# Rescheduling the attention stage: split constant initialisation, computed pacing of the first-pass logits, and a new order of work on Pool, SP and PE

A Trainium2 kernel in raw Bass, reviewed for correctness before it was run.

## The reference

~~~python
import numpy as np
import jax
import jax.numpy as jnp
def _softmax(x, axis=-1):
    return jax.nn.softmax(x, axis=axis)
def _gelu(x):
    return jax.nn.gelu(x, approximate=True)
def _silu(x):
    return jax.nn.silu(x)
def _sigmoid(x):
    return jax.nn.sigmoid(x)
def _layernorm(x, axis=-1, eps=1e-05):
    m = jnp.mean(x, axis=axis, keepdims=True)
    v = jnp.var(x, axis=axis, keepdims=True)
    return (x - m) / jnp.sqrt(v + eps)
def _scatter_add(tgt, idx, src, axis=0):
    return tgt.at[idx].add(src)
def _segment_sum(src, seg, n):
    return jax.ops.segment_sum(src, seg, n)
kernel_name = 'mk_seq_preln_d1_jaxref_r8_d5e567'
def setup_inputs(seed: int=0):
    np.random.seed(seed)
    _w = jnp.asarray
    def _L0_attn_setup():
        import jax, jax.numpy as jnp
        import numpy as np
        H = 16
        G = 16
        R = 4
        WIN = 64
        NEG = -1000000000.0
        key = jax.random.key(seed)
        ks = jax.random.split(key, 9)
        dm, D = (128, 128 // H)
        s = 0.02
        return {'x': jax.random.normal(ks[0], (1, 256, dm), dtype=jnp.float32), 'Wq': jax.random.normal(ks[1], (dm, dm), dtype=jnp.float32) * s, 'Wk': jax.random.normal(ks[2], (dm, dm), dtype=jnp.float32) * s, 'Wv': jax.random.normal(ks[3], (dm, dm), dtype=jnp.float32) * s, 'Wo': jax.random.normal(ks[4], (dm, dm), dtype=jnp.float32) * s, 'Wck': jax.random.normal(ks[5], (G * D, D), dtype=jnp.float32) * s, 'Wcv': jax.random.normal(ks[6], (G * D, D), dtype=jnp.float32) * s, 'Wg': jax.random.normal(ks[7], (D, 3), dtype=jnp.float32) * s, 'bg': jnp.zeros((3,), dtype=jnp.float32)}
    _L0_attn_in = _L0_attn_setup()
    def _L0_ffn_setup():
        import jax, jax.numpy as jnp
        import numpy as np
        D = 128
        F = 128
        E = 8
        K = 2
        B, T = (2, 256)
        def _moe_forward(x, router_w, w1, w2, shared_gate_up, shared_down, shared_gate_w):
            b, t, d = x.shape
            xf = x.reshape(-1, d)
            n = xf.shape[0]
            logits = xf @ router_w
            probs = jax.nn.softmax(logits, axis=-1)
            topw, topi = jax.lax.top_k(probs, K)
            combine = jnp.zeros((n, E), dtype=probs.dtype).at[jnp.arange(n)[:, None], topi].add(topw)
            h = jax.nn.silu(jnp.einsum('nd,edf->nef', xf, w1))
            ye = jnp.einsum('nef,efd->ned', h, w2)
            routed = jnp.einsum('ne,ned->nd', combine, ye)
            gu = xf @ shared_gate_up
            gate, up = (gu[:, :F], gu[:, F:])
            shared = jax.nn.silu(gate) * up @ shared_down
            shared = jax.nn.sigmoid(xf @ shared_gate_w) * shared
            return (routed + shared).reshape(b, t, d)
        key = jax.random.key(seed)
        ks = jax.random.split(key, 7)
        std = 0.02
        x = jax.random.normal(ks[0], (B, T, D), dtype=jnp.float32)
        router_w = jax.random.normal(ks[1], (D, E), dtype=jnp.float32) * std
        w1 = jax.random.normal(ks[2], (E, D, F), dtype=jnp.float32) * std
        w2 = jax.random.normal(ks[3], (E, F, D), dtype=jnp.float32) * std
        shared_gate_up = jax.random.normal(ks[4], (D, 2 * F), dtype=jnp.float32) * std
        shared_down = jax.random.normal(ks[5], (F, D), dtype=jnp.float32) * std
        shared_gate_w = jax.random.normal(ks[6], (D, 1), dtype=jnp.float32) * std
        return {'x': x, 'router_w': router_w, 'w1': w1, 'w2': w2, 'shared_gate_up': shared_gate_up, 'shared_down': shared_down, 'shared_gate_w': shared_gate_w}
    _L0_ffn_in = _L0_ffn_setup()
    _d = {'L0_attn_x': _L0_attn_in['x'], 'L0_attn_Wq': _L0_attn_in['Wq'], 'L0_attn_Wk': _L0_attn_in['Wk'], 'L0_attn_Wv': _L0_attn_in['Wv'], 'L0_attn_Wo': _L0_attn_in['Wo'], 'L0_attn_Wck': _L0_attn_in['Wck'], 'L0_attn_Wcv': _L0_attn_in['Wcv'], 'L0_attn_Wg': _L0_attn_in['Wg'], 'L0_attn_bg': _L0_attn_in['bg'], 'L0_ffn_router_w': _L0_ffn_in['router_w'], 'L0_ffn_w1': _L0_ffn_in['w1'], 'L0_ffn_w2': _L0_ffn_in['w2'], 'L0_ffn_shared_gate_up': _L0_ffn_in['shared_gate_up'], 'L0_ffn_shared_down': _L0_ffn_in['shared_down'], 'L0_ffn_shared_gate_w': _L0_ffn_in['shared_gate_w']}
    _x0 = _d['L0_attn_x']
    _d['L0_attn_x'] = jax.random.normal(jax.random.fold_in(jax.random.key(seed), 1), (4, 1024, 128), dtype=_x0.dtype)
    del _x0
    return _d
def reference(L0_attn_x, L0_attn_Wq, L0_attn_Wk, L0_attn_Wv, L0_attn_Wo, L0_attn_Wck, L0_attn_Wcv, L0_attn_Wg, L0_attn_bg, L0_ffn_router_w, L0_ffn_w1, L0_ffn_w2, L0_ffn_shared_gate_up, L0_ffn_shared_down, L0_ffn_shared_gate_w):
    def _L0_attn_ref(x, Wq, Wk, Wv, Wo, Wck, Wcv, Wg, bg):
        import jax, jax.numpy as jnp
        import numpy as np
        H = 16
        G = 16
        R = 4
        WIN = 64
        NEG = -1000000000.0
        B, T, dm = x.shape
        D = dm // H
        scale = float(np.sqrt(D))
        def split_heads(y):
            return y.reshape(B, T, H, D).transpose(0, 2, 1, 3)
        q = split_heads(x @ Wq)
        k = split_heads(x @ Wk)
        v = split_heads(x @ Wv)
        pad = -T % G
        T_pad = T + pad
        k_pad = jnp.pad(k, ((0, 0), (0, 0), (0, pad), (0, 0)))
        v_pad = jnp.pad(v, ((0, 0), (0, 0), (0, pad), (0, 0)))
        nb = T_pad // G
        k_c = k_pad.reshape(B, H, nb, G * D) @ Wck
        v_c = v_pad.reshape(B, H, nb, G * D) @ Wcv
        pos = jnp.arange(T)
        blk_end = (jnp.arange(nb) + 1) * G
        c_ok = pos[:, None] >= blk_end[None, :]
        s_b = jnp.einsum('bhtd,bhnd->bhtn', q, k_c) / scale
        logits_c = jnp.where(c_ok, s_b, NEG)
        out_c = jnp.einsum('bhtn,bhnd->bhtd', jax.nn.softmax(logits_c, axis=-1), v_c)
        out_c = out_c * jnp.any(c_ok, axis=-1)[:, None].astype(out_c.dtype)
        r_eff = min(R, nb)
        _, top_idx = jax.lax.top_k(logits_c, r_eff)
        tok = (top_idx[..., None] * G + jnp.arange(G)).reshape(B, H, T, r_eff * G)
        tok = jnp.clip(tok, 0, T_pad - 1)
        bi = jnp.arange(B)[:, None, None, None]
        hi = jnp.arange(H)[None, :, None, None]
        k_s = k_pad[bi, hi, tok]
        v_s = v_pad[bi, hi, tok]
        allowed = tok <= pos[None, None, :, None]
        logits_s = jnp.where(allowed, jnp.einsum('bhtd,bhtnd->bhtn', q, k_s) / scale, NEG)
        out_s = jnp.einsum('bhtn,bhtnd->bhtd', jax.nn.softmax(logits_s, axis=-1), v_s)
        out_s = out_s * jnp.any(allowed, axis=-1)[..., None].astype(out_s.dtype)
        wmask = (jnp.abs(pos[:, None] - pos[None, :]) <= WIN // 2) & (pos[:, None] >= pos[None, :])
        logits_l = jnp.where(wmask, jnp.einsum('bhtd,bhsd->bhts', q, k) / scale, NEG)
        out_l = jnp.einsum('bhts,bhsd->bhtd', jax.nn.softmax(logits_l, axis=-1), v)
        gates = jax.nn.softmax(q.mean(axis=1) @ Wg + bg, axis=-1)
        def merge(o):
            return o.transpose(0, 2, 1, 3).reshape(B, T, dm)
        out = gates[..., 0:1] * merge(out_c) + gates[..., 1:2] * merge(out_s) + gates[..., 2:3] * merge(out_l)
        return out @ Wo
    def _L0_ffn_ref(x, router_w, w1, w2, shared_gate_up, shared_down, shared_gate_w):
        import jax, jax.numpy as jnp
        import numpy as np
        D = 128
        F = 128
        E = 8
        K = 2
        B, T = (2, 256)
        def _moe_forward(x, router_w, w1, w2, shared_gate_up, shared_down, shared_gate_w):
            b, t, d = x.shape
            xf = x.reshape(-1, d)
            n = xf.shape[0]
            logits = xf @ router_w
            probs = jax.nn.softmax(logits, axis=-1)
            topw, topi = jax.lax.top_k(probs, K)
            combine = jnp.zeros((n, E), dtype=probs.dtype).at[jnp.arange(n)[:, None], topi].add(topw)
            h = jax.nn.silu(jnp.einsum('nd,edf->nef', xf, w1))
            ye = jnp.einsum('nef,efd->ned', h, w2)
            routed = jnp.einsum('ne,ned->nd', combine, ye)
            gu = xf @ shared_gate_up
            gate, up = (gu[:, :F], gu[:, F:])
            shared = jax.nn.silu(gate) * up @ shared_down
            shared = jax.nn.sigmoid(xf @ shared_gate_w) * shared
            return (routed + shared).reshape(b, t, d)
        return _moe_forward(x, router_w, w1, w2, shared_gate_up, shared_down, shared_gate_w)
    x = L0_attn_x
    x = x + _L0_attn_ref(_layernorm(x, axis=-1), L0_attn_Wq, L0_attn_Wk, L0_attn_Wv, L0_attn_Wo, L0_attn_Wck, L0_attn_Wcv, L0_attn_Wg, L0_attn_bg)
    x = x + _L0_ffn_ref(_layernorm(x, axis=-1), L0_ffn_router_w, L0_ffn_w1, L0_ffn_w2, L0_ffn_shared_gate_up, L0_ffn_shared_down, L0_ffn_shared_gate_w)
    return x
_drawn_inputs = setup_inputs
def setup_inputs(seed=0):
    import zlib
    import numpy as np
    out = dict(_drawn_inputs(seed))
    spreads = {'L0_attn_bg': (0.0, 0.8)}
    factors = {'L0_attn_Wq': 8.0,
     'L0_attn_Wk': 8.0,
     'L0_attn_Wv': 8.0,
     'L0_attn_Wo': 8.0,
     'L0_attn_Wck': 8.0,
     'L0_attn_Wcv': 8.0,
     'L0_attn_Wg': 8.0,
     'L0_ffn_router_w': 8.0,
     'L0_ffn_w1': 8.0,
     'L0_ffn_w2': 8.0,
     'L0_ffn_shared_gate_up': 8.0,
     'L0_ffn_shared_down': 8.0,
     'L0_ffn_shared_gate_w': 8.0}
    for name, (base, spread) in spreads.items():
        noise = np.random.default_rng([zlib.crc32(name.encode()), seed]).standard_normal(out[name].shape)
        drawn = base * np.exp(spread * noise) if base else spread * noise
        out[name] = jnp.asarray(drawn.astype(out[name].dtype))
    for name, factor in factors.items():
        out[name] = (out[name] * factor).astype(out[name].dtype)
    return out
~~~

## The kernel before

This version passed the check below.

Parts that the change does not touch are left out, as marked.

~~~python
from contextlib import ExitStack
import concourse.bass as bass
from concourse import mybir
F32 = mybir.dt.float32
BF16 = mybir.dt.bfloat16
ALU = mybir.AluOpType
ACT = mybir.ActivationFunctionType
AX = mybir.AxisListType
P = 128
B, T, DM = 4, 1024, 128
H, D = 16, 8
G, NB = 16, T // 16
TOP = 4
WIN = 32
TILES = B * T // P
NT = T // P
CH = 512
TC = CH // P
CHUNKS = B * T // CH
HC = T // CH
NK = T + NB
SCALE = float(D) ** -0.5
EPS = 1e-5
OUT_OF_REACH = -1e30
SENTINEL = -3e38
TAKEN = 3e38
HG = 4
GROUPS = B * H // HG
QUADS = H // HG
SP_Q = (0, 1, 2, 0, 1, 0)
SP_K = (0, 0, 0, 1, 1, 2)
R_SPLIT = 64
R_SHIFT = R_SPLIT + len(SP_Q) * D
ROWS = R_SHIFT + 3
E, F = 8, 128
K2 = 2
ds = bass.ds
BAND = P + WIN
SEL = [(c, j) for c in range(HC) for j in range(TC * (c + 1))]
SECOND = [("compressed", 0, 0)] + [x for c in range(HC) for x in
                                   [("selected", c, j) for j in range(TC * (c + 1))]
                                   + [("local", c, j) for j in range(TC * c, TC * (c + 1))]]
END = len(SECOND) + 1
BACK_AT = [SECOND.index(("local", c, TC * (c + 1) - 1)) + 2 for c in range(HC)]
def width(c, j):
    return min(CH, (c + 1) * CH - j * P)
def band_width(j):
    return BAND if j < NT - 1 else P
# ... lines 49 to 62 left out
B_SEL, B_LOC, B_BACK, B_USES = uses_of_b()
# ... lines 64 to 67 left out
    for i in range(NT):
        keys = (i + 1) * P
        for w, k0, local in ((min(keys, CH), max(keys - CH, 0), True), (max(keys - CH, 0), 0, False)):
            if w:
                n = CH // w
                out += [(i, tuple(range(h, h + n)), k0, w, local) for h in range(0, HG, n)]
        if i % TC == TC - 1:
            end.append(len(out))
    return out, end
A_UNITS, A_END = units_of_a()
A_USES = len(A_UNITS)
SLOTS = 3
A_AT = [u * SLOTS * len(SECOND) // A_USES for u in range(A_USES)]
M_WHAT = ([("logit", n) for n in range(4)] + [("bias", 0), ("bias", 1), ("prob", (0, 0)), ("prob", (0, 1)),
          ("prob", (1, 0)), ("prob", (1, 1)), ("shift", 0), ("shift", 1)])
M_USES = len(M_WHAT)
M_LOGIT = [M_WHAT.index(("logit", n)) for n in range(4)]
M_BIAS = [M_WHAT.index(("bias", n)) for n in range(2)]
M_PROB = [M_WHAT.index(("prob", (n, 1))) for n in range(2)]
M_SHIFT = [M_WHAT.index(("shift", n)) for n in range(2)]
FIRST_AT = {2: (0, 1), 3: (2, 3), 9: (4,), 11: (5, 6), 12: (7,), 14: (8,), 15: (9,), 17: (10,)}
LATE_SHIFT_AT = 1
EXP_AT = (10, 13)
LATE_SHIFT_AFTER = 1
MAX_AFTER = [7 + i for i in range(NT)]
MARK_AFTER = [9 + i for i in range(NT)]
BIAS_AFTER = [14, 18]
SHIFT_AFTER = 25
N_CONST = 29
def is_first(group):
    return isinstance(group[0], int) and group[0] == 0
def is_last(group):
    return isinstance(group[0], int) and group[0] == GROUPS - 1
def after(group):
    g, p, k = group
    return g + 1, 1 - p, k + p
def project(nc, dram, ident_f, ident_b):
    with ExitStack() as ctx:
        def sb(name, shape, dt=F32):
            return ctx.enter_context(nc.sbuf_tensor(name, shape, dt))
        def ps(name, shape, dt=F32):
            return ctx.enter_context(nc.psum_tensor(name, shape, dt))
        def sem(name):
            return ctx.enter_context(nc.semaphore(name))
        xs = sb("xs", [P, TILES, DM])
        wq = sb("wq", [P, DM])
# ... lines 114 to 168 left out
        N_W = 3 + H + 1 + 2 * H
# ... lines 170 to 176 left out
        def _(sp):
# ... lines 178 to 203 left out
            for b in range(B):
                sp.dma_start(dram["gates"][b], gates[:, b * NT:(b + 1) * NT, :]).then_inc(end_out, 16)
            sp.wait_ge(q_out, 3 * 16 * CHUNKS)
            sp.wait_ge(k_out, 3 * 16 * CHUNKS)
# ... lines 208 to 210 left out
        def _(pool):
            pool.memset(ident_f[:, :], 0.0).then_inc(const_step, 1)
            pool.memset(ident_b[:, :], 0.0).then_inc(const_step, 1)
            pool.memset(head_of_row[:, :], 1.0).then_inc(const_step, 1)
            pool.memset(late[:, :], 1.0).then_inc(const_step, 1)
            pool.memset(eps[:, :], EPS).then_inc(consts, 1)
            pool.wait_ge(const_step, 4)
            for m in (ident_f, ident_b):
                pool.affine_select(out=m[:, :], in_=m[:, :], compare_op=ALU.not_equal, fill=1.0, base=0,
# ... lines 220 to 222 left out
            pool.affine_select(out=head_of_row[:, :], in_=head_of_row[:, :], compare_op=ALU.is_ge, fill=0.0,
                               base=0, pattern=[[-D, H]], channel_multiplier=1).then_inc(const_step, 1)
            pool.wait_ge(const_step, 5)
            pool.affine_select(out=head_of_row[:, :], in_=head_of_row[:, :], compare_op=ALU.is_ge, fill=0.0,
                               base=D - 1, pattern=[[D, H]], channel_multiplier=-1).then_inc(consts, 1)
# ... lines 228 to 236 left out
        def _(act):
# ... lines 238 to 240 left out
            for h in range(H):
                rows = slice(h * D, (h + 1) * D)
                act.dma_start(wg_rep[rows, :], dram["wg"]).then_inc(w_in, 16)
                for i, name in enumerate(("wck", "wcv")):
                    act.dma_start(wc_rep[rows, i, :, :], dram[name].rearrange("(g d) e -> d g e", d=D)).then_inc(w_in, 16)
            act.wait_ge(consts, 1)
            def chunk(c):
                act.wait_ge(centre, c + 1)
                act.activation(squares[:, :, :], centred[:, :, :], ACT.Square).then_inc(squared, 1)
                act.wait_ge(sqsums, c + 1)
                act.activation(sdev[:, :], sqsum[:, :], ACT.Sqrt, bias=eps[:, 0:1], scale=1.0 / DM).then_inc(sdevs, 1)
                act.wait_ge(t_ps, c + 1)
                act.activation(normed_t[:, :], ps_t[:, :], ACT.Copy).then_inc(nt_done, 1)
# ... lines 254 to 277 left out
        def _(dve):
# ... lines 279 to 282 left out
            dve.wait_ge(wg_ps, 1)
            dve.tensor_scalar(wvg[:, DM:DM + 3], ps_w[:, DM:DM + 3], 1.0 / H, None, ALU.mult).then_inc(wvg_done, 1)
            def chunk(c):
                dve.wait_ge(x_in, 16 * CHUNKS)
                x = xs[:, ds(c * TC, TC), :]
                dve.tensor_reduce(total[:, :], x, AX.X, ALU.add).then_inc(sums, 1)
                dve.wait_ge(sums, c + 1)
                dve.tensor_scalar(mean[:, :], total[:, :], 1.0 / DM, None, ALU.mult).then_inc(means, 1)
                dve.wait_ge(means, c + 1)
                dve.tensor_tensor(centred[:, :, :], x, mean[:, :].unsqueeze(2).broadcast_to([P, TC, DM]),
                                  ALU.subtract).then_inc(centre, 1)
                dve.wait_ge(squared, c + 1)
                dve.tensor_reduce(sqsum[:, :], squares[:, :, :], AX.X, ALU.add).then_inc(sqsums, 1)
                dve.wait_ge(sdevs, c + 1)
                dve.reciprocal(rstd[:, :], sdev[:, :]).then_inc(rstds, 1)
                dve.wait_ge(rstds, c + 1)
                dve.wait_ge(centre, c + 1)
                dve.tensor_tensor(normed[:, :, :], centred[:, :, :],
                                  rstd[:, :].unsqueeze(2).broadcast_to([P, TC, DM]), ALU.mult).then_inc(norms, 1)
# ... lines 302 to 386 left out
def attend(nc, dram, ident_b, ident_f):
    with ExitStack() as ctx:
        def sb(name, shape, dt=F32):
            return ctx.enter_context(nc.sbuf_tensor(name, shape, dt))
        def ps(name, shape, dt=F32):
            return ctx.enter_context(nc.psum_tensor(name, shape, dt))
        def sem(name):
            return ctx.enter_context(nc.semaphore(name))
# ... lines 395 to 430 left out
        part = sb("part", [P, 3, TC, HG, D])
        part2 = sb("part2", [P, TC, HG, D])
        mixed = sb("mixed", [P, NT, HG * D])
        ps_a = ps("ps_a", [P, 2, CH])
        ps_b = ps("ps_b", [P, 2, 2, CH])
        ps_o = ps("ps_o", [P, CH])
        ps_m = ps("ps_m", [P, CH])
        ps_mb = ps_m[:, :].bitcast(BF16)
        loaded_first = [sem(f"loaded_first{p}") for p in range(2)]
        loaded = [sem(f"loaded{p}") for p in range(2)]
        bias_in = [[sem(f"bias_in{p}{n}") for n in range(2)] for p in range(2)]
        shift_in = [[sem(f"shift_in{p}{n}") for n in range(2)] for p in range(2)]
        consts, const_step, key_blocks, v_ready, zeros = map(sem, ("s_consts", "s_const_step", "key_blocks", "v_ready", "zeros"))
        m_full, m_free, a_full, a_read = map(sem, ("m_full", "m_free", "a_full", "a_read"))
        maxed, ranked, picked, bias_done = map(sem, ("maxed", "ranked", "picked", "bias_done"))
        centred_c, exp_c, bm_done, sel_done, shift_step = map(
            sem, ("centred_c", "exp_c", "bm_done", "sel_done", "shift_step"))
        b_full = sem("b_full")
        b_read = [sem(f"b_read{n}") for n in range(2)]
        pv_sel, pv_loc = map(sem, ("pv_sel", "pv_loc"))
        o_free, recip, gated_done, summed, mixed_done = map(
            sem, ("o_free", "recip", "gated_done", "summed", "mixed_done"))
        mixed_out = [sem(f"mixed_out{p}") for p in range(2)]
        ctx.enter_context(nc.allow_non_contiguous_dma(reason="rows of heads"))
        block = ctx.enter_context(nc.Block())
# ... lines 456 to 485 left out
        def _(sp):
            def load_first(group):
                g, p, k = group
                if not (isinstance(g, int) and g < 2):
                    sp.wait_ge(a_full, A_USES * (g - 1))
                load_splits(sp, q_first[p], "q", group, loaded_first[p])
                load_splits(sp, k_first[p], "k", group, loaded_first[p])
            def load_second(group):
                g, p, k = group
                if not (isinstance(g, int) and g < 2):
# ... lines 496 to 515 left out
            def place_shift(group, n):
# ... lines 517 to 519 left out
                for kind, q in enumerate((q_sel, q_loc)):
                    for s in range(3):
                        r0 = (3 * kind + s) * w
                        sp.dma_start(q[p][R_SHIFT + s:R_SHIFT + s + 1, n, :, :].rearrange("s h (i q) -> s (h i) q", q=P),
                                     shift_t[n][r0:r0 + w, :]).then_inc(shift_in[p][n], 16)
            def store(group, c):
                g, p, k = group
                sp.wait_ge(mixed_done, 2 * g + c + 1)
                b, quad = g // QUADS, g % QUADS
                sp.dma_start(dram["attn"][ds(b, 1), c * CH:(c + 1) * CH, ds(quad * HG * D, HG * D)]
                             .rearrange("a (i p) r -> p (a i) r", p=P), mixed[:, c * TC:(c + 1) * TC, :]).then_inc(mixed_out[c], 16)
            def step(second, first):
                if first and is_first(first):
                    sp.wait_ge(consts, N_CONST)
                    load_first(first)
                    load_second(first)
                    load_first(after(first))
                if second:
                    place_shift(second, 1)
                if first:
                    place(first, 0)
                if second:
                    store(second, 0)
                if first:
                    place(first, 1)
                    place_shift(first, 0)
                    if not (isinstance(first[0], int) and first[0] >= GROUPS - 2):
                        load_first(after(after(first)))
                if second:
                    store(second, 1)
                if first and not is_last(first):
                    load_second(after(first))
            steps(sp, step)
            for n in range(2):
                sp.wait_ge(mixed_out[n], 16 * GROUPS)
        @block.gpsimd
        def _(pool):
            for m in (cmask, causal_q, causal_k, band_q, band_k):
                pool.memset(m[...], 0.0).then_inc(const_step, 1)
            pool.memset(logit[:, :, :, 0:TOP], SENTINEL).then_inc(consts, 1)
            pool.memset(keys[0][0:R_SPLIT, 0, 0:T], 1.0).then_inc(const_step, 1)
            pool.memset(turn[:, 0:1], 0.0).then_inc(const_step, 1)
            pool.wait_ge(const_step, 7)
            def reach(m, base, pattern, multiplier, done):
                pool.affine_select(out=m, in_=m, compare_op=ALU.is_ge, fill=OUT_OF_REACH, base=base,
                                   pattern=pattern, channel_multiplier=multiplier).then_inc(done, 1)
            reach(cmask[:, :, :], -G, [[P, NT], [-G, NB]], 1, consts)
            reach(causal_q[:, :], 0, [[-1, TOP * G]], 1, consts)
            reach(causal_k[:, :], 0, [[1, TOP * G]], -1, consts)
            reach(band_q[:, :], 0, [[1, BAND]], -1, const_step)
            reach(band_k[:, :], 0, [[1, BAND]], -1, const_step)
            pool.affine_select(out=keys[0][0:NB, 0, 0:T], in_=keys[0][0:NB, 0, 0:T], compare_op=ALU.is_ge, fill=0.0,
                               base=0, pattern=[[1, T]], channel_multiplier=-G).then_inc(const_step, 1)
            pool.wait_ge(const_step, 10)
            reach(band_q[:, :], WIN, [[-1, BAND]], 1, consts)
            reach(band_k[:, :], WIN, [[-1, BAND]], 1, consts)
            pool.affine_select(out=keys[0][0:NB, 0, 0:T], in_=keys[0][0:NB, 0, 0:T], compare_op=ALU.is_ge, fill=0.0,
                               base=G - 1, pattern=[[-1, T]], channel_multiplier=G).then_inc(key_blocks, 1)
            def widen(group):
                g, p, k = group
                pool.wait_ge(loaded[p], 16 * N_LOAD2 * (k + 1))
                if not (isinstance(g, int) and g < 2):
                    pool.wait_ge(b_full, B_USES * (g - 1))
                pool.tensor_tensor(turn[:, 1:2], turn[:, 0:1], turn[:, 0:1], ALU.add)
                pool.tensor_copy(v_pad[p][:, :, :, 0:D], v_in[p][:, :, :].rearrange("p i (h d) -> p i h d", d=D)).then_inc(v_ready, 1)
            def centre(group, n):
                g, p, k = group
                at = slice(n * TC, (n + 1) * TC)
                pool.wait_ge(bias_done, 2 * g + n + 1)
                pool.tensor_tensor(prob_c[:, at, :, :], logit[:, at, :, TOP:], best[:, at, :, 0:1].broadcast_to([P, TC, HG, NB]),
                                   ALU.subtract).then_inc(centred_c, 1)
            def masked_max(group, n):
                g, p, k = group
                at = slice(n * TC, (n + 1) * TC)
                pool.wait_ge(a_read, A_USES * g + A_END[n])
                pool.wait_ge(bias_done, 2 * g + n + 1)
                if n or not is_first(group):
                    pool.wait_ge(sel_done, 2 * g + n)
                pool.tensor_tensor(sel_max[:, :, :, :], block_max[:, at, :, :], bias[:, at, :, :], ALU.add).then_inc(bm_done, 1)
            def total(group, c):
                g, p, k = group
                for n in range(2):
                    pool.wait_ge(b_read[n], b_count(g, B_BACK[c] + n) + 1)
                pool.tensor_tensor(part2[:, :, :, :], part[:, 0, :, :, :], part[:, 1, :, :, :], ALU.add).then_inc(summed, 1)
                pool.wait_ge(summed, 2 * g + c + 1)
                if not is_first(group):
                    pool.wait_ge(mixed_out[c], 16 * g)
                pool.tensor_tensor(mixed[:, c * TC:(c + 1) * TC, :].rearrange("p i (h d) -> p i h d", d=D),
                                   part2[:, :, :, :], part[:, 2, :, :, :], ALU.add).then_inc(mixed_done, 1)
            def step(second, first):
                if second:
                    masked_max(second, 1)
                if first:
                    widen(first)
                    centre(first, 0)
                if second:
                    total(second, 0)
                if first:
                    centre(first, 1)
                    masked_max(first, 0)
                if second:
                    total(second, 1)
            steps(pool, step)
        @block.scalar
        def _(act):
            def take(group, use):
                g, p, k = group
                what, n = M_WHAT[use]
                old = is_first(group)
                act.wait_ge(m_full, M_USES * g + use + 1)
                if what == "logit":
                    if not old:
# ... lines 632 to 654 left out
            def exps(group, n):
                g, p, k = group
                kind, c, j = SECOND[n]
                if kind == "selected":
                    r, w = SEL.index((c, j)), width(c, j)
                    for pair in range(2):
                        u = B_SEL[r] + pair
                        act.wait_ge(b_full, B_USES * g + u + 1)
                        if pair == 0 and not (is_first(group) and r < 2):
                            act.wait_ge(pv_sel, len(SEL) * g + r - 1)
                        act.activation(prob_s[r % 2][:, 2 * pair:2 * pair + 2, 0:w], ps_b[:, u % 2, :, 0:w],
                                       ACT.Exp).then_inc(b_read[u % 2], 1)
                elif kind == "local":
                    u, w = B_LOC[j], band_width(j)
                    act.wait_ge(b_full, B_USES * g + u + 1)
                    if not (is_first(group) and j < 3):
                        act.wait_ge(pv_loc, NT * g + max(j - 2, 0))
                    act.activation(prob_l[j % 4][:, :, 0:w].rearrange("p (a h) q -> p a h q", a=2),
                                   ps_b[:, u % 2, :, 0:2 * BAND].rearrange("p a (h q) -> p a h q", h=2)[:, :, :, 0:w],
                                   ACT.Exp).then_inc(b_read[u % 2], 1)
            def evacuate_comp(group):
                g, p, k = group
                for c in range(HC):
                    act.wait_ge(b_full, B_USES * g + c + 1)
                    act.activation(mixed_t[:, 2 + c, :], ps_b[:, c, 0, :], ACT.Copy).then_inc(b_read[c], 1)
            def evacuate(group, c, kind):
                g, p, k = group
                if kind == 0:
                    act.wait_ge(pv_sel, len(SEL) * g + (TC, len(SEL))[c])
                else:
                    act.wait_ge(pv_loc, NT * g + TC * (c + 1))
                if c or not is_first(group):
                    act.wait_ge(b_full, B_USES * g + (0, B_BACK[0] + 1)[c])
                act.activation(mixed_t[:, kind, :], ps_o[:, :], ACT.Copy).then_inc(o_free, 1)
            def step(second, first):
                for n in range(END + 1):
# ... lines 691 to 694 left out
                            exps(second, n)
                        kind, c, j = SECOND[min(n, len(SECOND)) - 1]
                        if 1 < n <= len(SECOND) and (kind, c) != (SECOND + [(None, 0, 0)])[n][:2]:
                            evacuate(second, c, ("selected", "local").index(kind))
                        if n == LATE_SHIFT_AT:
                            take(second, M_SHIFT[1])
                    if first:
                        for use in FIRST_AT.get(n, ()):
                            take(first, use)
                        for half in range(2):
                            if n == EXP_AT[half]:
                                exp_comp(first, half)
            act.wait_ge(consts, N_CONST)
            steps(act, step)
        @block.vector
        def _(dve):
            def rank(group, i):
                g, p, k = group
                if i % 2 == 0:
                    dve.wait_ge(m_free, M_USES * g + M_LOGIT[i // 2] + 1)
                    if not is_first(group):
                        dve.wait_ge(centred_c, 2 * (g - 1) + i // TC + 1)
                    dve.memset(pad[:, i // 2:i // 2 + 1], 0.0)
                for h in range(HG):
                    last = dve.max(best[:, i, h, :], logit[:, i, h, 0:TOP + NB // NT * (i + 1)])
                last.then_inc(maxed, 1)
            def mark(group, i):
                g, p, k = group
                w = TOP + NB // NT * (i + 1)
                dve.wait_ge(maxed, NT * g + i + 1)
                dve.memset(best[:, i, :, TOP:], SENTINEL).then_inc(ranked, 1)
                dve.wait_ge(ranked, NT * g + i + 1)
                dve.memset(pad[:, TC + i:TC + i + 1], 0.0)
                for h in range(HG):
                    last = dve.match_replace(marked[:, i, h, 0:w], best[:, i, h, :], logit[:, i, h, 0:w], TAKEN)
                last.then_inc(picked, 1)
            def set_bias(group, n):
                g, p, k = group
                at = slice(n * TC, (n + 1) * TC)
                dve.wait_ge(picked, NT * g + TC * (n + 1))
                if not is_first(group):
                    dve.wait_ge(m_full, M_USES * (g - 1) + M_BIAS[n] + 1)
# ... lines 737 to 739 left out
            def block_maxima(group, u):
# ... lines 741 to 743 left out
                bank = ps_a[:, u % 2, 0:len(heads) * w]
                dve.wait_ge(a_full, A_USES * g + u + 1)
                if u in (0, A_END[0]) and not is_first(group):
                    dve.wait_ge(bm_done, 2 * (g - 1) + n + 1)
# ... lines 748 to 758 left out
            def shifts(group, n):
# ... lines 760 to 766 left out
                s0 = 8 * g + 4 * n
                dve.tensor_scalar(shift[:, :, 0, :], peak[:, n, :, :], -1.0, None, ALU.mult).then_inc(shift_step, 1)
                dve.wait_ge(shift_step, s0 + 1)
                dve.scalar_tensor_tensor(peak_rest[:, :, :], peak[:, n, :, :], -1.0, shift[:, :, 0, :],
                                         ALU.mult, ALU.subtract).then_inc(shift_step, 1)
                dve.wait_ge(shift_step, s0 + 2)
                dve.tensor_copy(shift[:, :, 1, :], peak_rest[:, :, :]).then_inc(shift_step, 1)
                dve.wait_ge(shift_step, s0 + 3)
                dve.tensor_tensor(shift[:, :, 2, :], peak_rest[:, :, :], shift[:, :, 1, :], ALU.subtract).then_inc(shift_step, 1)
            def weigh(group, c):
                g, p, k = group
# ... lines 778 to 781 left out
                for n, (kinds, gates) in enumerate(((slice(0, 2), slice(1, 3)), (slice(2, 3), slice(0, 1)))):
# ... lines 783 to 786 left out
                    dve.reciprocal(weight[:, kinds, :, :], sums[:, :, :, :, D]).then_inc(recip, 1)
                    dve.wait_ge(recip, done + n + 1)
                    dve.tensor_tensor(gated[:, kinds, :, :], weight[:, kinds, :, :],
                                      gate[p][:, c * TC:(c + 1) * TC, gates].rearrange("p i s -> p s i").unsqueeze(3)
                                      .broadcast_to([P, m, TC, HG]), ALU.mult).then_inc(gated_done, 1)
                    dve.wait_ge(gated_done, done + n + 1)
                    for s in range(m):
                        last = dve.tensor_tensor(part[:, kinds.start + s, :, :, :], sums[:, s, :, :, 0:D],
# ... lines 795 to 806 left out
                    if first:
                        for i in range(NT):
                            if u == MAX_AFTER[i]:
                                rank(first, i)
                            if u == MARK_AFTER[i]:
                                mark(first, i)
                        if u in BIAS_AFTER:
                            set_bias(first, BIAS_AFTER.index(u))
                        if u == SHIFT_AFTER:
                            shifts(first, 0)
                if second:
                    weigh(second, 1)
            for p in range(2):
                dve.memset(vc_pad[p][:, :, :], 0.0).then_inc(zeros, 1)
                dve.memset(v_pad[p][:, :, :, :], 0.0).then_inc(zeros, 1)
                dve.memset(keys[p][R_SPLIT:ROWS, :, :], 1.0).then_inc(consts, 1)
                dve.memset(q_loc[p][0:R_SPLIT, :, :, :], 0.0).then_inc(consts, 1)
                dve.memset(q_first[p][0:R_SPLIT, :, :, :], 0.0).then_inc(consts, 1)
                dve.memset(k_first[p][0:R_SPLIT, :, :], 0.0).then_inc(consts, 1)
            dve.memset(marked[:, :, :, :], 0.0).then_inc(consts, 1)
            dve.memset(block_max[:, :, :, :], 0.0).then_inc(consts, 1)
            dve.wait_ge(zeros, 4)
            for p in range(2):
                dve.memset(v_pad[p][:, :, :, D:D + 1], 1.0).then_inc(consts, 1)
                for h in range(2):
                    dve.memset(vc_pad[p][h * NB:(h + 1) * NB, :, 32 * h + D:32 * h + D + 1], 1.0).then_inc(consts, 1)
            dve.wait_ge(key_blocks, 1)
            for p in range(2):
                for h in range(HG):
                    if p or h:
                        dve.tensor_copy(keys[p][0:NB, h, 0:T], keys[0][0:NB, 0, 0:T]).then_inc(consts, 1)
            dve.wait_ge(consts, N_CONST)
            steps(dve, step)
        @block.tensor
        def _(pe):
            def bank_m(group, use):
                g, p, k = group
                if not (is_first(group) and use == 0):
                    pe.wait_ge(m_free, M_USES * g + use)
            def first_part(group, use):
                g, p, k = group
                what, n = M_WHAT[use]
                if what == "logit":
                    if n == 0:
# ... lines 851 to 878 left out
                last.then_inc(m_full, 1)
            def logits_a(group, u):
                g, p, k = group
                i, heads, k0, w, local = A_UNITS[u]
                if u == 0:
                    pe.wait_ge(loaded_first[p], 16 * N_LOAD1 * (k + 1))
                if not (is_first(group) and u < 2):
                    pe.wait_ge(a_read, A_USES * g + u - 1)
                for n_h, h in enumerate(heads):
                    last = pe.matmul(ps_a[:, u % 2, n_h * w:(n_h + 1) * w], q_first[p][:, i // TC, h, i % TC * P:(i % TC + 1) * P],
# ... lines 889 to 941 left out
            def sums(group, n):
                g, p, k = group
                kind, c, j = SECOND[n]
                if kind == "selected":
                    r, w = SEL.index((c, j)), width(c, j)
                    if j == 0:
                        if c == 0:
                            pe.wait_ge(v_ready, g + 1)
                        if c or not is_first(group):
                            pe.wait_ge(o_free, 4 * g + 2 * c)
# ... lines 952 to 973 left out
                g, p, k = group
                pe.wait_ge(o_free, 4 * g + 2 * c + 2)
                for n, kinds in enumerate(((0, 1), (2 + c,))):
                    u = B_BACK[c] + n
                    bank_b(group, u)
                    for s, kind in enumerate(kinds):
                        for i in range(TC):
                            last = pe.transpose(ps_b[:, u % 2, s, i * P:(i + 1) * P], mixed_t[:, kind, i * P:(i + 1) * P], ident_f[:, :])
                    last.then_inc(b_full, 1)
            def step(second, first):
                for n in range(END + 1):
                    for slot in range(SLOTS):
                        if second:
                            if n < len(SECOND) and slot < 2:
                                logits_b(second, n, slot)
                            if slot == 2 and 1 < n <= len(SECOND):
                                sums(second, n - 1)
                            if slot == 2 and n in BACK_AT:
                                back(second, BACK_AT.index(n))
                        if first:
                            for u in range(A_USES):
                                if A_AT[u] == n * SLOTS + slot:
                                    logits_a(first, u)
                    if second and n == LATE_SHIFT_AT:
                        first_part(second, M_SHIFT[1])
                    if first:
                        for use in FIRST_AT.get(n, ()):
                            first_part(first, use)
            pe.wait_ge(consts, N_CONST)
            steps(pe, step)
def feed_forward(nc, dram, ident_f, ident_b):
    with ExitStack() as ctx:
        def sb(name, shape, dt=F32):
            return ctx.enter_context(nc.sbuf_tensor(name, shape, dt))
        def ps(name, shape, dt=F32):
            return ctx.enter_context(nc.psum_tensor(name, shape, dt))
        def sem(name):
            return ctx.enter_context(nc.semaphore(name))
        NE1 = E + 1
        PAD = 8 - K2
        wo = sb("wo", [P, DM])
# ... lines 1015 to 1066 left out
        N_W = 7
# ... lines 1068 to 1076 left out
        def _(sp):
# ... lines 1078 to 1082 left out
            chunks(sp, chunk)
            def store(c, p, k):
                sp.wait_ge(out_done, c + 1)
                sp.dma_start(dram["out"][ds(c * CH, CH), :].rearrange("(i p) n -> p i n", p=P), out_sb[:, :, :]).then_inc(stored, 16)
# ... lines 1087 to 1089 left out
        def _(pool):
            pool.memset(spread[:, :, :], 0.0).then_inc(const_step, 1)
            pool.memset(share_split[:, :, :], 0.0).then_inc(consts, 1)
            pool.memset(eps[:, :], EPS).then_inc(consts, 1)
            pool.memset(logit[:, :, 0:PAD], SENTINEL).then_inc(consts, 1)
            for s in range(3):
                pool.wait_ge(const_step, s + 1)
                pool.affine_select(out=spread[:, :, :], in_=spread[:, :, :], compare_op=ALU.not_equal, fill=1.0,
                                   base=-s * NE1, pattern=[[-1, NE1], [0, P]], channel_multiplier=1).then_inc(const_step, 1)
            pool.wait_ge(const_step, 4)
            def chunk(c, p, k):
                pool.wait_ge(centre, c + 1)
                if started(c):
                    pool.wait_ge(sqsums, c)
# ... lines 1104 to 1107 left out
        def _(act):
# ... lines 1109 to 1125 left out
            act.wait_ge(sqsums, CHUNKS)
            act.activation(sqsum[:, :], sqsum[:, :], ACT.Sqrt, bias=eps[:, 0:1], scale=1.0 / DM).then_inc(sdevs, 1)
            def copy_normed(c, p, k):
                act.wait_ge(t_ps, c + 1)
# ... lines 1130 to 1133 left out
                act.wait_ge(l_ps, c + 1)
                act.activation(logit[:, ds(c * TC, TC), PAD:], ps_y[:, :, 0:E], ACT.Copy).then_inc(l_done, 1)
                act.activation(share[:, ds(c * TC, TC), E:NE1], ps_y[:, :, E:NE1], ACT.Copy).then_inc(l_done, 1)
            chunks(act, copy_normed)
            act.wait_ge(l_done, 2 * CHUNKS)
            act.activation(share[:, :, E:NE1], share[:, :, E:NE1], ACT.Exp, scale=-1.0).then_inc(exp_done, 1)
            act.wait_ge(route, 2)
            act.activation(prob[:, :, :], prob[:, :, :], ACT.Exp).then_inc(exp_done, 1)
            for n in range(4):
                act.wait_ge(ct_ps, n + 1)
# ... lines 1144 to 1156 left out
        def _(dve):
            dve.wait_ge(x3_in, 16 * CHUNKS)
            dve.wait_ge(consts, 3)
            def residual(c, p, k):
# ... lines 1161 to 1165 left out
                dve.wait_ge(totals, c + 1)
                dve.tensor_scalar(mean[:, at], total[:, at], 1.0 / DM, None, ALU.mult).then_inc(means, 1)
                dve.wait_ge(means, c + 1)
                dve.tensor_tensor(centred[:, at, :], xr[:, at, :], mean[:, at].unsqueeze(2).broadcast_to([P, TC, DM]),
                                  ALU.subtract).then_inc(centre, 1)
                dve.wait_ge(squared, c + 1)
                dve.tensor_reduce(sqsum[:, at], squares[:, :, :], AX.X, ALU.add).then_inc(sqsums, 1)
# ... lines 1173 to 1187 left out
            dve.wait_ge(route, 1)
            dve.tensor_tensor(prob[:, :, :], logit[:, :, PAD:], best[:, :, 0:1].broadcast_to([P, TILES, E]), ALU.subtract).then_inc(route, 1)
            dve.memset(best[:, :, K2:], SENTINEL).then_inc(route, 1)
            dve.wait_ge(route, 3)
            for i in range(TILES):
                last = dve.match_replace(marked[:, i, :], best[:, i, :], logit[:, i, :], TAKEN)
            last.then_inc(route, 1)
            dve.wait_ge(exp_done, 2)
            dve.tensor_reduce(prob_sum[:, :], prob[:, :, :], AX.X, ALU.add).then_inc(route, 1)
            dve.tensor_scalar(share[:, :, E:NE1], share[:, :, E:NE1], 1.0, None, ALU.add).then_inc(route, 1)
            dve.wait_ge(route, 6)
            dve.reciprocal(prob_inv[:, :], prob_sum[:, :]).then_inc(route, 1)
            dve.reciprocal(share[:, :, E:NE1], share[:, :, E:NE1]).then_inc(route, 1)
            dve.tensor_scalar(chosen[:, :, :], marked[:, :, PAD:], TAKEN / 2, None, ALU.is_ge).then_inc(route, 1)
            dve.wait_ge(route, 9)
            dve.tensor_tensor(chosen[:, :, :], chosen[:, :, :], prob[:, :, :], ALU.mult).then_inc(route, 1)
# ... lines 1204 to 1315 left out
def program(nc, dram, made):
    dram["x"] = dram["x"].rearrange("b t n -> (b t) n")
    dram["out"] = dram["out"].rearrange("b t n -> (b t) n")
    for name, shape, dt in (("q", (B, 3 * D, HC, H, CH), BF16), ("k", (B, 3 * D, H, NK), BF16), ("v", (B, T, DM), F32),
                            ("vc", (B, NB, DM), F32), ("gates", (B, P, NT, 3), F32), ("attn", (B, T, DM), F32)):
        dram[name] = nc.dram_tensor(f"made_{name}", shape, dt, kind=made).ap()
    with nc.sbuf_tensor("ident_f", [P, P], F32) as ident_f, nc.sbuf_tensor("ident_b", [P, P], BF16) as ident_b:
# ... lines 1323 to 1325 left out
_INS = {"L0_attn_x": "x", "L0_attn_Wq": "wq", "L0_attn_Wk": "wk", "L0_attn_Wv": "wv", "L0_attn_Wo": "wo",
# ... lines 1327 to 1329 left out
def kernel(**inputs):
# ... lines 1331 to 1335 left out
    for name, short in _INS.items():
        a = np.ascontiguousarray(inputs[name])
        arrays[f"in_{short}"] = a
        dram[short] = nc.dram_tensor(f"in_{short}", a.shape, mybir.dt.from_np(a.dtype), kind="ExternalInput").ap()
    dram["out"] = nc.dram_tensor("out", (B, T, DM), F32, kind="ExternalOutput").ap()
# ... lines 1341 to 1343 left out
~~~

## The change

The change shortens the attention stage's start-up and evens out its steady state. Constants for buffer parity 0 and parity 1 get separate semaphores, so group 0 starts while parity 1 is still being filled, partly by Pool. The ones rows of `keys` are written as fp32 words that each hold two bf16 ones. `pace()` places the 38 first-pass units by estimated cost, and Pool, SP and the `ps_m` uses are reordered so that each group's bias, shift and probability work sits where its inputs are ready.

~~~diff
--- before.py
+++ after.py
@@ -1,5 +1,6 @@
 from contextlib import ExitStack
+import numpy as np
 import concourse.bass as bass
 from concourse import mybir
 F32 = mybir.dt.float32
 BF16 = mybir.dt.bfloat16
@@ -32,8 +33,9 @@
 R_SPLIT = 64
 R_SHIFT = R_SPLIT + len(SP_Q) * D
 ROWS = R_SHIFT + 3
 E, F = 8, 128
+PAIR_OF_ONES = float(np.array([0x3F803F80], np.uint32).view(np.float32)[0])
 K2 = 2
 ds = bass.ds
 BAND = P + WIN
 SEL = [(c, j) for c in range(HC) for j in range(TC * (c + 1))]
@@ -76,29 +78,50 @@
     return out, end
 A_UNITS, A_END = units_of_a()
 A_USES = len(A_UNITS)
 SLOTS = 3
-A_AT = [u * SLOTS * len(SECOND) // A_USES for u in range(A_USES)]
-M_WHAT = ([("logit", n) for n in range(4)] + [("bias", 0), ("bias", 1), ("prob", (0, 0)), ("prob", (0, 1)),
-          ("prob", (1, 0)), ("prob", (1, 1)), ("shift", 0), ("shift", 1)])
+def pace():
+    rest = []
+    for n in range(END + 1):
+        kind, c, j = SECOND[n] if n < len(SECOND) else (None, 0, 0)
+        slot = {"selected": 6 * width(c, j) / CH, "local": 4, "compressed": 5, None: 1}[kind]
+        rest += [slot, slot, slot + 5 * (n in BACK_AT)]
+    work = [0.6 + 0.25 * len(heads) * local + EXTRA.get(u, 0) for u, (i, heads, k0, w, local) in enumerate(A_UNITS)]
+    at, n, done, passed = [], 0, 0.0, 0.0
+    for u in range(A_USES):
+        while passed * sum(work) < done * sum(rest) and n < SLOTS * (END + 1) - 1:
+            passed += rest[n]
+            n += 1
+        at.append(n)
+        done += work[u]
+    return at
+M_WHAT = ([("logit", n) for n in range(4)] + [("bias", 0), ("bias", 1), ("shift", 0), ("prob", (0, 0)),
+          ("prob", (0, 1)), ("prob", (1, 0)), ("prob", (1, 1)), ("shift", 1)])
 M_USES = len(M_WHAT)
 M_LOGIT = [M_WHAT.index(("logit", n)) for n in range(4)]
 M_BIAS = [M_WHAT.index(("bias", n)) for n in range(2)]
 M_PROB = [M_WHAT.index(("prob", (n, 1))) for n in range(2)]
 M_SHIFT = [M_WHAT.index(("shift", n)) for n in range(2)]
-FIRST_AT = {2: (0, 1), 3: (2, 3), 9: (4,), 11: (5, 6), 12: (7,), 14: (8,), 15: (9,), 17: (10,)}
-LATE_SHIFT_AT = 1
-EXP_AT = (10, 13)
+FIRST_AT = {2: (0,), 3: (1,), 4: (2,), 5: (3,), 12: (4,), 14: (5,), 16: (6,), 17: (7,), 18: (8,), 19: (9,), 20: (10,)}
+LATE_SHIFT_AT = 2
+EXP_AT = (15, 17)
 LATE_SHIFT_AFTER = 1
-MAX_AFTER = [7 + i for i in range(NT)]
-MARK_AFTER = [9 + i for i in range(NT)]
-BIAS_AFTER = [14, 18]
-SHIFT_AFTER = 25
-N_CONST = 29
+MAX_AFTER = [6 + i for i in range(NT)]
+MARK_AFTER = [8 + i for i in range(NT)]
+BIAS_AFTER = [13, 17]
+SHIFT_AFTER = 24
+EXTRA = {LATE_SHIFT_AFTER: 1.6, SHIFT_AFTER: 1.6, BIAS_AFTER[0]: 0.6, BIAS_AFTER[1]: 0.6}
+for after_unit in MAX_AFTER + MARK_AFTER:
+    EXTRA[after_unit] = EXTRA.get(after_unit, 0) + 0.45
+A_AT = pace()
+N_CONST = (18, 11)
 def is_first(group):
     return isinstance(group[0], int) and group[0] == 0
 def is_last(group):
     return isinstance(group[0], int) and group[0] == GROUPS - 1
+def before(group):
+    g, p, k = group
+    return g - 1, 1 - p, k - 1 + p
 def after(group):
     g, p, k = group
     return g + 1, 1 - p, k + p
 def project(nc, dram, ident_f, ident_b):
@@ -439,9 +462,10 @@
         loaded_first = [sem(f"loaded_first{p}") for p in range(2)]
         loaded = [sem(f"loaded{p}") for p in range(2)]
         bias_in = [[sem(f"bias_in{p}{n}") for n in range(2)] for p in range(2)]
         shift_in = [[sem(f"shift_in{p}{n}") for n in range(2)] for p in range(2)]
-        consts, const_step, key_blocks, v_ready, zeros = map(sem, ("s_consts", "s_const_step", "key_blocks", "v_ready", "zeros"))
+        consts = [sem(f"s_consts{p}") for p in range(2)]
+        const_step, key_blocks, v_ready, zeros = map(sem, ("s_const_step", "key_blocks", "v_ready", "zeros"))
         m_full, m_free, a_full, a_read = map(sem, ("m_full", "m_free", "a_full", "a_read"))
         maxed, ranked, picked, bias_done = map(sem, ("maxed", "ranked", "picked", "bias_done"))
         centred_c, exp_c, bm_done, sel_done, shift_step = map(
             sem, ("centred_c", "exp_c", "bm_done", "sel_done", "shift_step"))
@@ -529,53 +553,59 @@
                 sp.dma_start(dram["attn"][ds(b, 1), c * CH:(c + 1) * CH, ds(quad * HG * D, HG * D)]
                              .rearrange("a (i p) r -> p (a i) r", p=P), mixed[:, c * TC:(c + 1) * TC, :]).then_inc(mixed_out[c], 16)
             def step(second, first):
                 if first and is_first(first):
-                    sp.wait_ge(consts, N_CONST)
+                    sp.wait_ge(consts[0], N_CONST[0])
                     load_first(first)
-                    load_second(first)
+                    sp.wait_ge(consts[1], N_CONST[1])
                     load_first(after(first))
                 if second:
                     place_shift(second, 1)
+                    if not is_first(second):
+                        store(before(second), 1)
                 if first:
+                    load_second(first)
                     place(first, 0)
                 if second:
                     store(second, 0)
                 if first:
                     place(first, 1)
                     place_shift(first, 0)
                     if not (isinstance(first[0], int) and first[0] >= GROUPS - 2):
                         load_first(after(after(first)))
-                if second:
+                elif second:
                     store(second, 1)
-                if first and not is_last(first):
-                    load_second(after(first))
             steps(sp, step)
             for n in range(2):
                 sp.wait_ge(mixed_out[n], 16 * GROUPS)
         @block.gpsimd
         def _(pool):
             for m in (cmask, causal_q, causal_k, band_q, band_k):
                 pool.memset(m[...], 0.0).then_inc(const_step, 1)
-            pool.memset(logit[:, :, :, 0:TOP], SENTINEL).then_inc(consts, 1)
+            pool.memset(logit[:, :, :, 0:TOP], SENTINEL).then_inc(consts[0], 1)
             pool.memset(keys[0][0:R_SPLIT, 0, 0:T], 1.0).then_inc(const_step, 1)
             pool.memset(turn[:, 0:1], 0.0).then_inc(const_step, 1)
             pool.wait_ge(const_step, 7)
             def reach(m, base, pattern, multiplier, done):
                 pool.affine_select(out=m, in_=m, compare_op=ALU.is_ge, fill=OUT_OF_REACH, base=base,
                                    pattern=pattern, channel_multiplier=multiplier).then_inc(done, 1)
-            reach(cmask[:, :, :], -G, [[P, NT], [-G, NB]], 1, consts)
-            reach(causal_q[:, :], 0, [[-1, TOP * G]], 1, consts)
-            reach(causal_k[:, :], 0, [[1, TOP * G]], -1, consts)
+            reach(cmask[:, :, :], -G, [[P, NT], [-G, NB]], 1, consts[0])
+            reach(causal_q[:, :], 0, [[-1, TOP * G]], 1, consts[0])
+            reach(causal_k[:, :], 0, [[1, TOP * G]], -1, consts[0])
             reach(band_q[:, :], 0, [[1, BAND]], -1, const_step)
             reach(band_k[:, :], 0, [[1, BAND]], -1, const_step)
             pool.affine_select(out=keys[0][0:NB, 0, 0:T], in_=keys[0][0:NB, 0, 0:T], compare_op=ALU.is_ge, fill=0.0,
                                base=0, pattern=[[1, T]], channel_multiplier=-G).then_inc(const_step, 1)
             pool.wait_ge(const_step, 10)
-            reach(band_q[:, :], WIN, [[-1, BAND]], 1, consts)
-            reach(band_k[:, :], WIN, [[-1, BAND]], 1, consts)
+            reach(band_q[:, :], WIN, [[-1, BAND]], 1, consts[0])
+            reach(band_k[:, :], WIN, [[-1, BAND]], 1, consts[0])
             pool.affine_select(out=keys[0][0:NB, 0, 0:T], in_=keys[0][0:NB, 0, 0:T], compare_op=ALU.is_ge, fill=0.0,
                                base=G - 1, pattern=[[-1, T]], channel_multiplier=G).then_inc(key_blocks, 1)
+            pool.memset(v_pad[1][:, :, :, :], 0.0).then_inc(const_step, 1)
+            for m in (q_first[1][0:R_SPLIT, :, :, :], k_first[1][0:R_SPLIT, :, :], q_loc[1][0:R_SPLIT, :, :, :]):
+                pool.memset(m, 0.0).then_inc(consts[1], 1)
+            pool.wait_ge(const_step, 11)
+            pool.memset(v_pad[1][:, :, :, D:D + 1], 1.0).then_inc(consts[1], 1)
             def widen(group):
                 g, p, k = group
                 pool.wait_ge(loaded[p], 16 * N_LOAD2 * (k + 1))
                 if not (isinstance(g, int) and g < 2):
@@ -607,17 +637,15 @@
                 pool.tensor_tensor(mixed[:, c * TC:(c + 1) * TC, :].rearrange("p i (h d) -> p i h d", d=D),
                                    part2[:, :, :, :], part[:, 2, :, :, :], ALU.add).then_inc(mixed_done, 1)
             def step(second, first):
                 if second:
-                    masked_max(second, 1)
-                if first:
-                    widen(first)
-                    centre(first, 0)
-                if second:
                     total(second, 0)
                 if first:
+                    centre(first, 0)
+                    masked_max(first, 0)
+                    widen(first)
                     centre(first, 1)
-                    masked_max(first, 0)
+                    masked_max(first, 1)
                 if second:
                     total(second, 1)
             steps(pool, step)
         @block.scalar
@@ -703,9 +731,9 @@
                             take(first, use)
                         for half in range(2):
                             if n == EXP_AT[half]:
                                 exp_comp(first, half)
-            act.wait_ge(consts, N_CONST)
+            act.wait_ge(consts[0], N_CONST[0])
             steps(act, step)
         @block.vector
         def _(dve):
             def rank(group, i):
@@ -815,28 +843,35 @@
                         if u == SHIFT_AFTER:
                             shifts(first, 0)
                 if second:
                     weigh(second, 1)
+            def zero(m, done):
+                dve.memset(m, 0.0).then_inc(done, 1)
+            def ones_of_keys(p):
+                rows = keys[p][R_SPLIT:ROWS, :, :].rearrange("r h n -> r (h n)").bitcast(F32)
+                dve.memset(rows, PAIR_OF_ONES).then_inc(consts[p], 1)
+            zero(q_first[0][0:R_SPLIT, :, :, :], consts[0])
+            zero(k_first[0][0:R_SPLIT, :, :], consts[0])
+            ones_of_keys(0)
+            zero(q_loc[0][0:R_SPLIT, :, :, :], consts[0])
+            zero(vc_pad[0][:, :, :], zeros)
+            zero(vc_pad[1][:, :, :], zeros)
+            zero(v_pad[0][:, :, :, :], zeros)
+            zero(marked[:, :, :, :], consts[0])
+            zero(block_max[:, :, :, :], consts[0])
+            dve.wait_ge(zeros, 3)
+            dve.memset(v_pad[0][:, :, :, D:D + 1], 1.0).then_inc(consts[0], 1)
             for p in range(2):
-                dve.memset(vc_pad[p][:, :, :], 0.0).then_inc(zeros, 1)
-                dve.memset(v_pad[p][:, :, :, :], 0.0).then_inc(zeros, 1)
-                dve.memset(keys[p][R_SPLIT:ROWS, :, :], 1.0).then_inc(consts, 1)
-                dve.memset(q_loc[p][0:R_SPLIT, :, :, :], 0.0).then_inc(consts, 1)
-                dve.memset(q_first[p][0:R_SPLIT, :, :, :], 0.0).then_inc(consts, 1)
-                dve.memset(k_first[p][0:R_SPLIT, :, :], 0.0).then_inc(consts, 1)
-            dve.memset(marked[:, :, :, :], 0.0).then_inc(consts, 1)
-            dve.memset(block_max[:, :, :, :], 0.0).then_inc(consts, 1)
-            dve.wait_ge(zeros, 4)
-            for p in range(2):
-                dve.memset(v_pad[p][:, :, :, D:D + 1], 1.0).then_inc(consts, 1)
                 for h in range(2):
-                    dve.memset(vc_pad[p][h * NB:(h + 1) * NB, :, 32 * h + D:32 * h + D + 1], 1.0).then_inc(consts, 1)
+                    dve.memset(vc_pad[p][h * NB:(h + 1) * NB, :, 32 * h + D:32 * h + D + 1], 1.0).then_inc(consts[p], 1)
             dve.wait_ge(key_blocks, 1)
             for p in range(2):
+                if p:
+                    ones_of_keys(1)
                 for h in range(HG):
                     if p or h:
-                        dve.tensor_copy(keys[p][0:NB, h, 0:T], keys[0][0:NB, 0, 0:T]).then_inc(consts, 1)
-            dve.wait_ge(consts, N_CONST)
+                        dve.tensor_copy(keys[p][0:NB, h, 0:T], keys[0][0:NB, 0, 0:T]).then_inc(consts[p], 1)
+            dve.wait_ge(consts[0], N_CONST[0])
             steps(dve, step)
         @block.tensor
         def _(pe):
             def bank_m(group, use):
@@ -982,25 +1017,25 @@
                     last.then_inc(b_full, 1)
             def step(second, first):
                 for n in range(END + 1):
                     for slot in range(SLOTS):
+                        if first:
+                            for u in range(A_USES):
+                                if A_AT[u] == n * SLOTS + slot:
+                                    logits_a(first, u)
                         if second:
                             if n < len(SECOND) and slot < 2:
                                 logits_b(second, n, slot)
                             if slot == 2 and 1 < n <= len(SECOND):
                                 sums(second, n - 1)
                             if slot == 2 and n in BACK_AT:
                                 back(second, BACK_AT.index(n))
-                        if first:
-                            for u in range(A_USES):
-                                if A_AT[u] == n * SLOTS + slot:
-                                    logits_a(first, u)
                     if second and n == LATE_SHIFT_AT:
                         first_part(second, M_SHIFT[1])
                     if first:
                         for use in FIRST_AT.get(n, ()):
                             first_part(first, use)
-            pe.wait_ge(consts, N_CONST)
+            pe.wait_ge(consts[0], N_CONST[0])
             steps(pe, step)
 def feed_forward(nc, dram, ident_f, ident_b):
     with ExitStack() as ctx:
         def sb(name, shape, dt=F32):
~~~

## The check

The check is the build for the chip, then a run in the instruction-level simulator with its race detector on. The run must end, and the outputs must be finite and agree with the reference within bounds. The ways it can end:

A. it passes
B. a data race: two accesses to the same memory (SBUF, PSUM or DRAM) that nothing orders, a PSUM bank conflict among them
C. a semaphore race: a wait that different increments can meet, or an increment or clear that is not ordered with a wait and can change what the wait sees
D. deadlock or hang: instructions wait on each other for ever, whether the build finds the cycle, the simulator stops, or the run times out
E. NaN or inf turns up in an output or on the way
F. wrong values: finite, but they differ from the reference by more than the check allows
G. a read of memory that was never written or still holds another tile's data, or an access out of bounds
H. the build refuses the kernel: no space, an operand or instruction that the hardware rules do not allow, or a check of the builder such as low-precision accumulation
I. the chip stops the program with an error

## The review, before the run

**Constant counts.**
- `consts[0]`: Pool adds 6 (`logit`, `cmask`, two causal, two band). DVE adds 12: `q_first`, `k_first`, `keys`, `q_loc`, `marked`, `block_max`, the `v_pad` ones, two `vc_pad` ones and three key copies. The total is 18.
- `consts[1]`: Pool adds 4. DVE adds 2 `vc_pad`, 1 `ones_of_keys(1)` and 4 copies. The total is 11. Both match `N_CONST = (18, 11)`.
- `zeros` reaches 3. `const_step` reaches 7, 10 and 11 exactly at its waits.

**Parity 1 without a direct wait.** Only SP waits on `consts[1]`, before `load_first(after(first))`. PE reaches `q_first[1]` and `k_first[1]` through `loaded_first[1]`. It reaches the parity-1 second-pass operands through loads that SP issues later, and `v_pad[1]` through `v_ready`. Pool's `widen` waits on `loaded[p]` first, so every path is ordered.

**Bit pattern.** 0x3F803F80 is a finite fp32 whose halves are both bf16 1.0. A row of HG*NK = 4352 bf16 elements, the expected shape, is an even count. The widening `bitcast` is new here, but its layout is contiguous.

**SP reuse.** `gate[p]` is still read by `weigh(g-2, 1)`. `load_second(g)` now follows `store(before(second), 1)`, which waits for `mixed_done` of that group, so the old protection survives. Stores to half 1 cover groups 0 to 14 through `before` and group 15 through `elif second`. That is 16 stores, as the final wait expects. `total(s, 1)` needs `mixed_out[1]` at 16*s, and SP issues that store early in the same step.

**Pool order.** `masked_max(g, 1)` needs all 38 reads and `sel_done` 2g+1, which comes from `shifts(g, 0)` at unit 24. It no longer waits for the next step. `bm_done` still rises in order. `part2` is reused by adjacent totals, but the next total follows a DVE `weigh`, which must itself wait for the previous total to release `part`. `prob_c` is protected because `rank` waits on `m_free` past every `ps_m` use of the earlier group.

**Pacing, the main deadlock risk.** PE can run only two units beyond the last one DVE has read.
- The costs sum to 289 and 42.4. `A_AT` comes out as 0, 3, 6, 7, 9, 10, 12, 16, 18, 21, 24, 27, 29, 31, 33 and so on, and ends at 68. The last loop slot is 22*3+2 = 68, so every unit is issued.
- `rank(0)` sits after unit 6 and needs logit use 0 at n=2. PE would block only at unit 9, slot 21 (n=7). Later ranks have similar room.
- Bias 0 at n=12 needs DVE unit 13, slot 31. Bias 1 at n=14 needs unit 17, slot 37. Shift 0 at n=16 needs unit 24, slot 44. Each unit is issued before PE reaches that wait.
- The late shift at n=2 needs units 0 and 1, slots 0 and 3, plus the `masked_max` of the previous step.
- `exp_comp` at 15 and 17 precedes probability uses 7 and 9 at n=17 and n=19.

**`ps_m` order.** Uses 0 to 10 ascend in `FIRST_AT`. Use 11 runs at n=2, before the next group's use 0, in the same order on PE and ACT. The `M_*` indices are derived from `M_WHAT`.

**Least trust.** The unit after which DVE runs `weigh(second, 0)` is not shown. The back transpose is at slot 32, so it must lie at unit 11 or later. A position derived from `A_AT` would fit.

Numerics are unchanged, because the same operations run on the same values.

Chances: A 86%, B 4%, C 2%, D 4%, E 0.5%, F 1%, G 0.5%, H 1.5%, I 0.5%.

Forecast: A

## The result

The version passed the check.

## Why

The run shows only that the version passed. No earlier try and no run with a part left out is shown, so the explanation rests on the printed code. Every "would have" below is not run.

**Split constants.** `consts[0]` collects 6 increments on Pool and 12 on DVE. `consts[1]` collects 4 and 7. These are the totals in `N_CONST = (18, 11)`, so each wait is met only when every increment has landed. ACT, DVE and PE wait only on `consts[0]`. Parity 1 is covered because `sp.wait_ge(consts[1], N_CONST[1])` precedes the first `load_first(after(first))`, and PE and Pool reach parity-1 buffers after loads that SP issues later. If that SP wait had been dropped, the first loads into `q_first[1]` and `k_first[1]` would no longer have been ordered after Pool's memsets of rows below `R_SPLIT`; whether the two touch the same rows is not shown. A count of 12 in place of 11 would have stopped SP for ever.

**The copies into `keys[1]`.** They read `keys[0][0:NB, 0, 0:T]` and may still run after `consts[0]` is full. NB is 64, which equals `R_SPLIT`. The loads, by the row names, go to rows from `R_SPLIT` up, so nothing rewrites that source.

**The ones rows.** `PAIR_OF_ONES` has the bits 0x3F803F80, two bf16 ones in one finite fp32 word. `HG * NK` is 4 × 1088 = 4352 bf16, or 2176 whole words.

**SP order.** `load_second(first)` now comes after `store(before(second), 1)`. When `first` is group g, that store waits for `mixed_done` of half 1 of group g−2, which lies downstream of the last `weigh` that read `gate[p]`. `before` inverts `after` exactly. Half 1 is stored for groups 0 to 14 through `before` and for group 15 through `elif second`, 16 stores against `16 * GROUPS`. Had the branch been left out, the last group's half would not have been stored and the final SP wait would have stood for ever.

**Pool order.** `masked_max(first, 1)` now follows `masked_max(first, 0)` in one step. Both write the single `sel_max`. The second waits for `sel_done` at 2g+1, so the half-0 values are consumed before they are overwritten.

**Pacing.** PE may run two units past the last unit DVE has read: `pe.wait_ge(a_read, A_USES * g + u - 1)`. The costs sum to 289 and 42.4. Units 13, 17 and 24 fall on slots 31, 37 and 44. PE waits for bias 0, bias 1 and shift 0 after n = 12, 14 and 16, whose slots end at 38, 44 and 50, so each unit is issued before the wait that needs its DVE work.

The end of the list is tight. Before unit 37, `done` is 41.8, which asks for about 284.9 of `rest`, while only 283 has passed at slot 68. The guard `n < SLOTS * (END + 1) - 1` stops there. Without it the unit would take slot 69, which the PE loop never visits. `a_full` would then rise by 37 a group while DVE waits for 38, so group 1's first unit could meet group 0's wait for unit 37 with the wrong data in the bank, and group 1's own wait for unit 37 could not be met.

**`ps_m` order.** `FIRST_AT` issues uses 0 to 10 in rising order and use 11 follows at `LATE_SHIFT_AT`. PE and ACT walk the same table, and the `M_*` indices come from `M_WHAT`.

**Not settled.** The DVE place of `weigh(second, 0)` is left out. Pool runs `total(second, 0)` before `masked_max(first, 0)`. So that `weigh` must come before DVE needs the half-0 maxima at unit 24. The pass implies that it does, but the line is not shown. The bodies of `steps`, `uses_of_b` and part of `load_second` are also left out. Whether the new schedule is faster is not shown.

## On a chip

The pass says nothing of whether the cost weights in `pace()` match real durations, which affects speed, and no chip run is shown. The Trainium skill's SBUF page says that GpSimd and DVE fully block each other over a shared port pair in some modes, and lists copies among the DVE operations that can enter them, so the start-up memsets moved to Pool may overlap less with DVE's key copies on a chip than the split suggests.

## The review in hindsight

The forecast was right. Two steps decided it: the count of both constant semaphores against `N_CONST`, and the calculation of `A_AT` set against `FIRST_AT` and the two-unit lead of PE over DVE. The gate-buffer argument through `store(before(second), 1)` was also carried out on the code.

One point about the pacing went unsaid. The review wrote that the list "ends at 68" and "The last loop slot is 22*3+2 = 68, so every unit is issued." The conclusion is correct, but it does not say that the guard in `pace()` is what holds unit 37 at 68. By the printed weights the unclamped loop would have given 69.

The place of least trust was well chosen, since the DVE position of `weigh(second, 0)` is left out.

## What to carry to other kernels

When one constants semaphore is split by buffer parity, recount each half over all engines, and for every engine that no longer waits on a half, find the later wait that still reaches it. When a schedule is computed from weights, work out the last entries by hand: here only the clamp keeps the final unit inside the slots that the PE loop visits. When an in-order engine's tasks are moved, check that each task now in front does not need something that comes later from the work behind it.
